# A change to a kernel

A Trainium2 kernel in Tile for eight cores. Each change is traced through the code before it is run; then its result is given, and at the end why.

## The inputs

From the reference program:

~~~python
kernel_name = 'mk_conv_seq_d2_conv_nchw64_dc40f8'
~~~

The reference program's inputs, by name, type and shape, before any split over the cores:

~~~text
x: bfloat16 [4, 64, 80, 80]
L0_conv_mask: bfloat16 [1, 1, 80, 80]
L1_conv_mask: bfloat16 [1, 1, 80, 80]
~~~

## The kernel

This version passes the check below.

~~~python
import numpy as np
import concourse.bass as bass
import concourse.tile as tile
from concourse import mybir
BF = mybir.dt.bfloat16
F32 = mybir.dt.float32
ACTF = mybir.ActivationFunctionType
ALU = mybir.AluOpType
AX = mybir.AxisListType
PSUM = bass.MemoryType.PSUM
W = 41
M0 = 42
FL = 1856
NT = 13
SC = 10.0
ESC = 1e-4
GRP = [list(range(8))]
def input_shard_spec():
    return {"x": ("core_a", None, None, None)}
def _tables():
    ident = np.eye(128, dtype=np.float32)
    offs = [dy * W + dx for dy in (-1, 0, 1) for dx in (-1, 0, 1)]
    band = np.zeros((3, 128, 128), np.float32)
    for k in (-1, 0, 1):
        for m in range(128):
            for d in offs:
                r = m + d - 128 * k
                if 0 <= r < 128:
                    band[k + 1, r, m] = 1.0
    valid = np.zeros((128, 14), np.float32)
    for t in range(14):
        for p in range(128):
            l = 128 * t + p
            y, x = divmod(l, W)
            valid[p, t] = 0.0 if (y < 40 and x < 40) else -30000.0
    flag = np.ones((8, 128), np.float32)
    flag[3] = 0.0
    flag[7] = 0.0
    return ident, band, valid, flag
def kernel(tc, ins, outs):
    nc = tc.nc
    x = ins["x"]
    out = outs[0]
    ident_np, band_np, valid_np, flag_np = _tables()
    cst = np.concatenate([ident_np, band_np[0], band_np[1], band_np[2], np.full((128, 128), 0.125, np.float32), valid_np], axis=1)
    d_cst = nc.inline_tensor(cst.astype(np.float32))
    d_flag = nc.inline_tensor(flag_np.reshape(8 * 128, 1))
    pid = nc.partition_id()
    q = pid % 4
    g4 = nc.s_assert_within((pid // 4) * 4, 0, 4)
    with tc.tile_pool(name="const", bufs=1) as cp, \
         tc.tile_pool(name="big", bufs=2) as bp, \
         tc.tile_pool(name="img", bufs=1) as ip, \
         tc.tile_pool(name="small", bufs=2) as sp, \
         tc.tile_pool(name="pg", bufs=3, space=PSUM) as pg, \
         tc.tile_pool(name="po", bufs=1, space=PSUM) as po, \
         tc.tile_pool(name="pm", bufs=2, space=PSUM) as pm:
        C = cp.tile([128, 654], F32, name="C")
        nc.gpsimd.dma_start(C[:], d_cst[:])
        flag = cp.tile([128, 1], F32, name="flag")
        nc.gpsimd.dma_start(flag[:], d_flag[bass.ds(pid * 128, 128), :])
        identF = C[:, 0:128]
        bandF = [C[:, 128 * (k + 1):128 * (k + 2)] for k in range(3)]
        eighth = C[:, 512:640]
        vbias = C[:, 640:654]
        identB = cp.tile([128, 128], BF, name="identB")
        nc.vector.tensor_copy(identB[:], identF)
        ones32 = cp.tile([128, 32], BF, name="ones32")
        nc.vector.memset(ones32[:], 1.0)
        half = cp.tile([128, 14], F32, name="half")
        nc.vector.memset(half[:], 0.5)
        def rows41(ap, r0, n):
            return ap[:, M0 + W * r0: M0 + W * (r0 + n)].rearrange("p (a b) -> p a b", b=W)
        def unit(PB, u):
            Fa = bp.tile([128, FL], BF, name="Fa")
            Fb = bp.tile([128, FL], BF, name="Fb")
            Fc = bp.tile([67, FL], BF, name="Fc")
            Fd = bp.tile([67, FL], BF, name="Fd")
            f = PB[1][0:64]
            nc.gpsimd.memset(Fa[64:128, FL - 64:FL], 0.0)
            nc.gpsimd.memset(Fb[64:128, FL - 64:FL], 0.0)
            nc.gpsimd.memset(Fc[64:67, :], 0.0)
            nc.gpsimd.memset(Fd[64:67, :], 0.0)
            nc.sync.dma_start(Fa[0:64, :], f)
            nc.sync.dma_start(Fa[64:128, 0:FL - 1], PB[1][0:64, 1:FL])
            nc.sync.dma_start(Fb[0:64, :], f)
            nc.sync.dma_start(Fb[64:128, 0:FL - W], PB[1][0:64, W:FL])
            nc.sync.dma_start(Fc[0:64, :], f)
            nc.sync.dma_start(Fd[0:64, :], f)
            bT = bp.tile([128, 14, 2, 128], BF, name="bT")
            for v in (1, 0):
                for h in range(2):
                    pt = pm.tile([128, 8, 128], BF, name="pt", tag="pm")
                    lo, hi = 8 * h, min(14, 8 * h + 8)
                    for t in range(lo, hi):
                        nc.tensor.transpose(pt[:, t - lo, :], PB[v][:, M0 + 128 * t:M0 + 128 * t + 128], identB[:])
                    nc.vector.tensor_copy(bT[:, lo:hi, v, :], pt[:, 0:hi - lo, :])
            C2 = sp.tile([128, 16], F32, name="C2")
            nc.vector.memset(C2[:], 0.0)
            sq = sp.tile([128, 14, 64], F32, name="sq")
            nc.vector.tensor_tensor(sq[:], bT[:, :, 1, 0:64], bT[:, :, 1, 0:64], op=ALU.mult)
            nc.vector.reduce_sum(C2[:, 1:15], sq[:], axis=AX.X)
            pn = pm.tile([128, 512], F32, name="pn", tag="pm")
            for k in range(3):
                nc.tensor.matmul(pn[:, 0:14], bandF[k], C2[:, k:k + 14], start=(k == 0), stop=(k == 2))
            n2 = sp.tile([128, 14], F32, name="n2")
            nc.vector.tensor_scalar(n2[:], pn[:, 0:14], ESC * ESC, None, op0=ALU.max)
            xn = sp.tile([128, 14], F32, name="xn")
            nc.gpsimd.tensor_tensor(xn[:], n2[:], half[:], op=ALU.pow)
            sl = sp.tile([128, 14], F32, name="sl")
            nc.vector.reciprocal(sl[:], xn[:])
            nc.vector.tensor_scalar(sl[:], sl[:], SC, None, op0=ALU.mult)
            xhl = sp.tile([128, 28], BF, name="xhl")
            nc.vector.tensor_copy(xhl[:, 0:14], xn[:])
            nc.vector.tensor_tensor(xhl[:, 14:28], xn[:], xhl[:, 0:14], op=ALU.subtract)
            xp = pm.tile([28, 1024], BF, name="xp", tag="pm")
            nc.tensor.transpose(xp[:, 0:128], xhl[:], identB[:])
            xr = sp.tile([28, 2, 128], BF, name="xr")
            nc.vector.tensor_copy(xr[:, 0, :], xp[:, 0:128])
            nc.vector.tensor_scalar(xr[:, 1, :], xp[:, 0:128], -1.0, None, op0=ALU.mult)
            o = M0 + 42
            L = FL - o
            for row, (lo, sgn, T) in enumerate([(0, 0, Fc), (0, 0, Fc), (14, 0, Fc)]):
                nc.scalar.dma_start(T[64 + row:65 + row, o:o + 1664], xr[lo:lo + 13, 0, :])
            for row, lo in enumerate([0, 14, 0]):
                nc.scalar.dma_start(Fd[64 + row:65 + row, o:o + 1664], xr[lo:lo + 13, 1, :])
                nc.scalar.dma_start(Fd[64 + row:65 + row, o + 1664:FL], xr[lo + 13:lo + 14, 1, 0:FL - o - 1664])
            A = bp.tile([128, 13, 12, 42], BF, name="A")
            nc.gpsimd.memset(A[:, :, 0, :], 0.0)
            nc.gpsimd.memset(A[:, :, :, 0:1], 0.0)
            nc.gpsimd.memset(A[:, :, :, 41:42], 0.0)
            def mv(F, K, off):
                a = F[0:K, bass.ds(q * 410 + (M0 + off), 451)]
                return a.rearrange("p (a b) -> p a b", b=W)[:, :, 0:40]
            Zp = pg.tile([128, 512], F32, name="Zp", tag="z", bufs=1)
            for t in range(NT):
                P = pg.tile([128, 512], F32, name="P")
                Pv = P[:, 0:440].rearrange("p (a b) -> p a b", b=40)
                for i, dy in enumerate((-1, 0, 1)):
                    off = dy * W - 1
                    nc.tensor.matmul(Pv, Fa[:, M0 + 128 * t + off:M0 + 128 * t + off + 128], mv(Fa, 128, off), start=(i == 0), stop=False)
                off = -W + 1
                nc.tensor.matmul(Pv, Fb[:, M0 + 128 * t + off:M0 + 128 * t + off + 128], mv(Fb, 128, off), start=False, stop=False)
                off = W + 1
                nc.tensor.matmul(Pv, Fc[:, M0 + 128 * t + off:M0 + 128 * t + off + 128], mv(Fd, 67, off), start=False, stop=True)
                nc.scalar.activation(A[:, t, 1:12, 1:41], Pv, ACTF.Exp, bias=vbias[:, t:t + 1], scale=sl[:, t:t + 1])
            for t in range(NT):
                gq = t % 4
                nc.tensor.matmul(Zp[32 * gq:32 * gq + 32, 0:440].rearrange("p (a b) -> p a b", b=40), ones32[:], A[:, t, 1:12, 1:41], start=(t < 4), stop=(t >= 9), skip_group_check=True)
            Zs = sp.tile([128, 440], F32, name="Zs")
            nc.vector.tensor_scalar(Zs[:], Zp[:, 0:440], 1e-20, None, op0=ALU.add)
            Zb = pm.tile([128, 512], F32, name="Zb", tag="pm")
            nc.tensor.matmul(Zb[:, 0:440], eighth, Zs[:], start=True, stop=True)
            R32 = sp.tile([128, 440], F32, name="R32")
            nc.vector.reciprocal(R32[:], Zb[:, 0:440])
            R = sp.tile([128, 11, 40], BF, name="R")
            nc.vector.tensor_copy(R[:].rearrange("p a b -> p (a b)"), R32[:])
            nc.vector.tensor_scalar(R[:, 10, :], R32[:, 400:440], flag[:, 0:1], None, op0=ALU.mult)
            for t in range(NT):
                nc.vector.tensor_tensor(A[:, t, 1:12, 1:41], A[:, t, 1:12, 1:41], R[:], op=ALU.mult)
            Af = A[:].rearrange("p t a b -> p t (a b)")
            B = bp.tile([128, 14, 462], BF, name="B", bufs=1)
            nc.gpsimd.memset(B[0:41, 0, :], 0.0)
            nc.gpsimd.memset(B[:, 13, :], 0.0)
            nc.sync.dma_start(B[41:128, 0:13, :], Af[0:87, :, 0:462])
            nc.sync.dma_start(B[0:41, 1:14, :], Af[87:128, :, 0:462])
            nc.vector.tensor_tensor(B[:, 0:13, :], B[:, 0:13, :], Af[:, :, 42:504], op=ALU.add)
            D = bp.tile([128, 14, 462], BF, name="D", bufs=1)
            nc.gpsimd.memset(D[0:1, 0, :], 0.0)
            nc.sync.dma_start(D[1:128, :, 1:462], B[0:127, :, 0:461])
            nc.sync.dma_start(D[0:1, 1:14, 1:462], B[127:128, 0:13, 0:461])
            nc.vector.tensor_tensor(D[:, :, 1:462], D[:, :, 1:462], B[:, :, 1:462], op=ALU.add)
            O = []
            for v in range(2):
                Ov = po.tile([128, 512], F32, name=f"O{v}")
                O.append(Ov)
                for t in range(14):
                    K = 128 if t < 13 else 17
                    nc.tensor.matmul(Ov[:, 0:451].rearrange("p (a b) -> p a b", b=W), bT[0:K, t, v, :], D[0:K, t, :].rearrange("p (a b) -> p a b", b=42)[:, :, 1:42], start=(t == 0), stop=(t == 13))
            return [o_[:, 0:451].rearrange("p (a b) -> p a b", b=W) for o_ in O]
        PBs = [[[ip.tile([128, FL], BF, name=f"PB{L}{b}{v}") for v in range(2)] for b in range(2)] for L in range(2)]
        for b in range(2):
            X = bp.tile([128, 40, 80], BF, name="X", bufs=1)
            nc.sync.dma_start(X[0:64], x[b, :, 0:80:2, :])
            nc.sync.dma_start(X[64:128], x[b, :, 1:80:2, :])
            for v in (1, 0):
                P_ = PBs[0][b][v]
                nc.gpsimd.memset(P_[:], 0.0)
                nc.vector.tensor_copy(rows41(P_[0:64], 0, 40)[:, :, (1 - v):(1 - v) + 40], X[0:64, :, (1 - v):80:2])
                nc.vector.tensor_copy(rows41(P_[64:128], 1, 40)[:, :, (1 - v):(1 - v) + 40], X[64:128, :, (1 - v):80:2])
        every = [ip.tile([128, 8, 902], BF, name=f"every{b}") for b in range(2)]
        for b in range(2):
            O = unit(PBs[0][b], b)
            PL = sp.tile([128, 2, 451], BF, name="PL")
            nc.vector.memset(PL[:], 0.0)
            for v in range(2):
                dst = PL[:, v, :].rearrange("p (a b) -> p a b", b=W)
                nc.vector.tensor_copy(dst[:, :, (1 - v):(1 - v) + 40], O[v][:, :, (1 - v):(1 - v) + 40])
            with tc.collective(replica_groups=GRP, shared_outs=[every[b][:]], sems=1) as cc:
                (recv,) = cc.sems
                inc = cc.remote_dma_broadcast_einops(every[b][:], PL[:].rearrange("p a b -> p (a b)"), remote_sem=recv, repeat="R p f -> S p R f")
                cc.wait_inc(recv, inc, acquire=[every[b][:]])
            for v in range(2):
                P_ = PBs[1][b][v]
                nc.gpsimd.memset(P_[:], 0.0)
                nc.sync.dma_start(P_[:, M0 + W:M0 + W + 1640].rearrange("p (a b) -> p a b", b=410), every[b][:, bass.ds(g4, 4), v * 451 + 41:v * 451 + 451])
                nc.sync.dma_start(P_[:, M0:M0 + W].unsqueeze(1), every[b][:, bass.ds(g4, 1), v * 451:v * 451 + 41])
                nc.vector.memset(P_[0:64, M0 + 40 * W:M0 + 41 * W], 0.0)
                nc.vector.memset(P_[64:128, M0:M0 + W], 0.0)
        ev2 = [e[:].rearrange("p r f -> p (r f)")[:, 0:7040].rearrange("p (r f) -> p r f", f=880) for e in every]
        for b in range(2):
            O = unit(PBs[1][b], 2 + b)
            Y = sp.tile([128, 11, 80], BF, name="Y")
            for v in range(2):
                nc.vector.tensor_copy(Y[:, :, (1 - v):80:2], O[v][:, :, (1 - v):(1 - v) + 40])
            with tc.collective(replica_groups=GRP, shared_outs=[ev2[b]], sems=1) as cc:
                (recv,) = cc.sems
                inc = cc.remote_dma_broadcast_einops(ev2[b], Y[:].rearrange("p a b -> p (a b)"), remote_sem=recv, repeat="R p f -> S p R f")
                cc.wait_inc(recv, inc, acquire=[ev2[b]])
            for r in range(8):
                bb, qq = 2 * (r // 4) + b, r % 4
                s = ev2[b][:, r, :].rearrange("p (a b) -> p a b", b=80)
                j0 = 0 if qq == 0 else 1
                j1 = 10 if qq == 3 else 11
                nc.sync.dma_start(out[bb, :, 20 * qq + 2 * j0:20 * qq + 2 * j1 - 1:2, :], s[0:64, j0:j1, :])
                nc.sync.dma_start(out[bb, :, 20 * qq + 1:20 * qq + 20:2, :], s[64:128, 1:11, :])
~~~

## The check

Each version is built for the chip and then run in the instruction-level simulator with its race detector on. The run must end, and the outputs must be finite and agree with the reference within bounds. A version can fail by a data race, a semaphore race, a deadlock, NaN or inf, wrong values, a read of memory that it has not written, or a refusal by the build. The simulator fills memory that was never written with NaN and refuses most reads of bytes that still belong to an earlier tile. Tile gives a tile its slot at its first write; tiles of one tag take their slots in the order in which the code first writes them, while other ready work may be reordered; a deadlock over slots is found when the kernel is built.

## Change 1, to the kernel above

~~~diff
--- before.py
+++ after.py
@@ -15,6 +15,8 @@
 SC = 10.0
 ESC = 1e-4
 GRP = [list(range(8))]
+CH = [(0, 3), (3, 6), (6, 9), (9, 11), (11, 13)]
+XO = M0 + 42
 def input_shard_spec():
     return {"x": ("core_a", None, None, None)}
 def _tables():
@@ -42,7 +44,7 @@
     x = ins["x"]
     out = outs[0]
     ident_np, band_np, valid_np, flag_np = _tables()
-    cst = np.concatenate([ident_np, band_np[0], band_np[1], band_np[2], np.full((128, 128), 0.125, np.float32), valid_np], axis=1)
+    cst = np.concatenate([ident_np, valid_np, band_np[0], band_np[1], band_np[2]], axis=1)
     d_cst = nc.inline_tensor(cst.astype(np.float32))
     d_flag = nc.inline_tensor(flag_np.reshape(8 * 128, 1))
     pid = nc.partition_id()
@@ -55,38 +57,63 @@
          tc.tile_pool(name="pg", bufs=3, space=PSUM) as pg, \
          tc.tile_pool(name="po", bufs=1, space=PSUM) as po, \
          tc.tile_pool(name="pm", bufs=2, space=PSUM) as pm:
-        C = cp.tile([128, 654], F32, name="C")
-        nc.gpsimd.dma_start(C[:], d_cst[:])
+        def rows41(ap, r0, n):
+            return ap[:, M0 + W * r0: M0 + W * (r0 + n)].rearrange("p (a b) -> p a b", b=W)
+        Xs = []
+        for b in range(2):
+            X = ip.tile([128, 40, 80], BF, name=f"X{b}")
+            nc.sync.dma_start(X[0:64], x[b, :, 0:80:2, :])
+            Xs.append(X)
+            nc.sync.dma_start(X[64:128], x[b, :, 1:80:2, :])
+        C = cp.tile([128, 526], F32, name="C")
+        nc.gpsimd.dma_start(C[:, 0:142], d_cst[:, 0:142])
+        nc.gpsimd.dma_start(C[:, 142:526], d_cst[:, 142:526])
         flag = cp.tile([128, 1], F32, name="flag")
         nc.gpsimd.dma_start(flag[:], d_flag[bass.ds(pid * 128, 128), :])
-        identF = C[:, 0:128]
-        bandF = [C[:, 128 * (k + 1):128 * (k + 2)] for k in range(3)]
-        eighth = C[:, 512:640]
-        vbias = C[:, 640:654]
+        vbias = C[:, 128:142]
+        bandF = [C[:, 142 + 128 * k:270 + 128 * k] for k in range(3)]
         identB = cp.tile([128, 128], BF, name="identB")
-        nc.vector.tensor_copy(identB[:], identF)
+        nc.vector.tensor_copy(identB[:], C[:, 0:128])
         ones32 = cp.tile([128, 32], BF, name="ones32")
         nc.vector.memset(ones32[:], 1.0)
-        half = cp.tile([128, 14], F32, name="half")
-        nc.vector.memset(half[:], 0.5)
-        def rows41(ap, r0, n):
-            return ap[:, M0 + W * r0: M0 + W * (r0 + n)].rearrange("p (a b) -> p a b", b=W)
-        def unit(PB, u):
+        eighth = cp.tile([128, 128], BF, name="eighth")
+        nc.vector.memset(eighth[:], 0.125)
+        As = [ip.tile([128, 13, 12, 42], BF, name=f"A{b}") for b in range(2)]
+        Bs = [ip.tile([128, 14, 462], BF, name=f"B{b}") for b in range(2)]
+        Ds = [ip.tile([128, 14, 462], BF, name=f"D{b}") for b in range(2)]
+        for b in range(2):
+            nc.gpsimd.memset(As[b][:, :, 0, :], 0.0)
+            nc.gpsimd.memset(As[b][:, :, :, 0:1], 0.0)
+            nc.gpsimd.memset(As[b][:, :, :, 41:42], 0.0)
+            nc.gpsimd.memset(Bs[b][0:41, 0, :], 0.0)
+            nc.gpsimd.memset(Bs[b][:, 13, :], 0.0)
+            nc.gpsimd.memset(Ds[b][0:1, 0, :], 0.0)
+        def new_PB(b):
+            PB = [ip.tile([128, FL], BF, name=f"PB{b}{v}") for v in range(2)]
+            for v in range(2):
+                P_ = PB[v]
+                nc.gpsimd.memset(P_[:, 0:M0 + W], 0.0)
+                nc.gpsimd.memset(P_[:, M0 + 40 * W:FL], 0.0)
+                c = 40 if v == 1 else 0
+                nc.gpsimd.memset(rows41(P_[:], 0, 41)[:, :, c:c + 1], 0.0)
+            return PB
+        def prep(PB):
+            s = {}
             Fa = bp.tile([128, FL], BF, name="Fa")
             Fb = bp.tile([128, FL], BF, name="Fb")
             Fc = bp.tile([67, FL], BF, name="Fc")
-            Fd = bp.tile([67, FL], BF, name="Fd")
+            Fd = bp.tile([67, 451], BF, name="Fd")
             f = PB[1][0:64]
-            nc.gpsimd.memset(Fa[64:128, FL - 64:FL], 0.0)
-            nc.gpsimd.memset(Fb[64:128, FL - 64:FL], 0.0)
-            nc.gpsimd.memset(Fc[64:67, :], 0.0)
-            nc.gpsimd.memset(Fd[64:67, :], 0.0)
-            nc.sync.dma_start(Fa[0:64, :], f)
+            nc.gpsimd.memset(Fa[64:128, FL - 2:FL], 0.0)
+            nc.gpsimd.memset(Fb[64:128, FL - 42:FL], 0.0)
+            nc.gpsimd.memset(Fc[64:67, 0:XO], 0.0)
+            nc.gpsimd.memset(Fc[64:67, XO + 1664:FL], 0.0)
+            nc.vector.tensor_copy(Fa[0:64, :], f)
             nc.sync.dma_start(Fa[64:128, 0:FL - 1], PB[1][0:64, 1:FL])
-            nc.sync.dma_start(Fb[0:64, :], f)
+            nc.vector.tensor_copy(Fb[0:64, :], f)
             nc.sync.dma_start(Fb[64:128, 0:FL - W], PB[1][0:64, W:FL])
-            nc.sync.dma_start(Fc[0:64, :], f)
-            nc.sync.dma_start(Fd[0:64, :], f)
+            nc.vector.tensor_copy(Fc[0:64, :], f)
+            nc.sync.dma_start(Fd[0:64, :], PB[1][0:64, bass.ds(q * 410 + XO, 451)])
             bT = bp.tile([128, 14, 2, 128], BF, name="bT")
             for v in (1, 0):
                 for h in range(2):
@@ -94,133 +121,169 @@
                     lo, hi = 8 * h, min(14, 8 * h + 8)
                     for t in range(lo, hi):
                         nc.tensor.transpose(pt[:, t - lo, :], PB[v][:, M0 + 128 * t:M0 + 128 * t + 128], identB[:])
-                    nc.vector.tensor_copy(bT[:, lo:hi, v, :], pt[:, 0:hi - lo, :])
-            C2 = sp.tile([128, 16], F32, name="C2")
-            nc.vector.memset(C2[:], 0.0)
-            sq = sp.tile([128, 14, 64], F32, name="sq")
-            nc.vector.tensor_tensor(sq[:], bT[:, :, 1, 0:64], bT[:, :, 1, 0:64], op=ALU.mult)
-            nc.vector.reduce_sum(C2[:, 1:15], sq[:], axis=AX.X)
-            pn = pm.tile([128, 512], F32, name="pn", tag="pm")
-            for k in range(3):
-                nc.tensor.matmul(pn[:, 0:14], bandF[k], C2[:, k:k + 14], start=(k == 0), stop=(k == 2))
-            n2 = sp.tile([128, 14], F32, name="n2")
-            nc.vector.tensor_scalar(n2[:], pn[:, 0:14], ESC * ESC, None, op0=ALU.max)
-            xn = sp.tile([128, 14], F32, name="xn")
-            nc.gpsimd.tensor_tensor(xn[:], n2[:], half[:], op=ALU.pow)
-            sl = sp.tile([128, 14], F32, name="sl")
-            nc.vector.reciprocal(sl[:], xn[:])
-            nc.vector.tensor_scalar(sl[:], sl[:], SC, None, op0=ALU.mult)
-            xhl = sp.tile([128, 28], BF, name="xhl")
-            nc.vector.tensor_copy(xhl[:, 0:14], xn[:])
-            nc.vector.tensor_tensor(xhl[:, 14:28], xn[:], xhl[:, 0:14], op=ALU.subtract)
-            xp = pm.tile([28, 1024], BF, name="xp", tag="pm")
-            nc.tensor.transpose(xp[:, 0:128], xhl[:], identB[:])
-            xr = sp.tile([28, 2, 128], BF, name="xr")
-            nc.vector.tensor_copy(xr[:, 0, :], xp[:, 0:128])
-            nc.vector.tensor_scalar(xr[:, 1, :], xp[:, 0:128], -1.0, None, op0=ALU.mult)
-            o = M0 + 42
-            L = FL - o
-            for row, (lo, sgn, T) in enumerate([(0, 0, Fc), (0, 0, Fc), (14, 0, Fc)]):
-                nc.scalar.dma_start(T[64 + row:65 + row, o:o + 1664], xr[lo:lo + 13, 0, :])
-            for row, lo in enumerate([0, 14, 0]):
-                nc.scalar.dma_start(Fd[64 + row:65 + row, o:o + 1664], xr[lo:lo + 13, 1, :])
-                nc.scalar.dma_start(Fd[64 + row:65 + row, o + 1664:FL], xr[lo + 13:lo + 14, 1, 0:FL - o - 1664])
-            A = bp.tile([128, 13, 12, 42], BF, name="A")
-            nc.gpsimd.memset(A[:, :, 0, :], 0.0)
-            nc.gpsimd.memset(A[:, :, :, 0:1], 0.0)
-            nc.gpsimd.memset(A[:, :, :, 41:42], 0.0)
-            def mv(F, K, off):
-                a = F[0:K, bass.ds(q * 410 + (M0 + off), 451)]
+                    if h == 0:
+                        nc.vector.tensor_copy(bT[:, lo:hi, v, :], pt[:, 0:hi - lo, :])
+                    else:
+                        nc.scalar.copy(bT[:, lo:hi, v, :], pt[:, 0:hi - lo, :])
+                if v == 1:
+                    C2 = sp.tile([128, 16], F32, name="C2")
+                    nc.vector.memset(C2[:], 0.0)
+                    sq = sp.tile([128, 14, 64], F32, name="sq")
+                    nc.vector.tensor_tensor(sq[:], bT[:, :, 1, 0:64], bT[:, :, 1, 0:64], op=ALU.mult)
+                    nc.vector.reduce_sum(C2[:, 1:15], sq[:], axis=AX.X)
+                    pn = pm.tile([128, 512], F32, name="pn", tag="pm")
+                    for k in range(3):
+                        nc.tensor.matmul(pn[:, 0:14], bandF[k], C2[:, k:k + 14], start=(k == 0), stop=(k == 2))
+                    n2 = sp.tile([128, 14], F32, name="n2")
+                    nc.vector.tensor_scalar(n2[:], pn[:, 0:14], ESC * ESC, None, op0=ALU.max)
+                    xn = sp.tile([128, 14], F32, name="xn")
+                    nc.scalar.activation(xn[:], n2[:], ACTF.Ln)
+                    nc.scalar.activation(xn[:], xn[:], ACTF.Exp, scale=0.5)
+                    rx = sp.tile([128, 14], F32, name="rx")
+                    nc.vector.reciprocal(rx[:], xn[:])
+                    nc.vector.tensor_tensor(rx[:], rx[:], n2[:], op=ALU.mult)
+                    nc.vector.tensor_tensor(xn[:], xn[:], rx[:], op=ALU.add)
+                    nc.vector.tensor_scalar(xn[:], xn[:], 0.5, None, op0=ALU.mult)
+                    sl = sp.tile([128, 14], F32, name="sl")
+                    nc.vector.reciprocal(sl[:], xn[:])
+                    nc.vector.tensor_scalar(sl[:], sl[:], SC, None, op0=ALU.mult)
+                    xhl = sp.tile([128, 28], BF, name="xhl")
+                    nc.vector.tensor_copy(xhl[:, 0:14], xn[:])
+                    nc.vector.tensor_tensor(xhl[:, 14:28], xn[:], xhl[:, 0:14], op=ALU.subtract)
+                    xp = pm.tile([28, 1024], BF, name="xp", tag="pm")
+                    nc.tensor.transpose(xp[:, 0:128], xhl[:], identB[:])
+                    xr = sp.tile([28, 2, 128], BF, name="xr")
+                    nc.vector.tensor_copy(xr[:, 0, :], xp[:, 0:128])
+                    nc.vector.tensor_scalar(xr[:, 1, :], xp[:, 0:128], -1.0, None, op0=ALU.mult)
+                    for row, lo in enumerate([0, 0, 14]):
+                        nc.scalar.dma_start(Fc[64 + row:65 + row, XO:XO + 1664], xr[lo:lo + 13, 0, :])
+                    Xn = sp.tile([67, 1792], BF, name="Xn")
+                    for row, lo in enumerate([0, 14, 0]):
+                        nc.scalar.dma_start(Xn[64 + row:65 + row, :], xr[lo:lo + 14, 1, :])
+                    nc.scalar.dma_start(Fd[64:67, :], Xn[64:67, bass.ds(q * 410, 451)])
+            s.update(Fa=Fa, Fb=Fb, Fc=Fc, Fd=Fd, bT=bT, sl=sl)
+            return s
+        def gram(s, A):
+            Fa, Fb, Fc, Fd, sl = s["Fa"], s["Fb"], s["Fc"], s["Fd"], s["sl"]
+            def mv(F, off):
+                a = F[:, bass.ds(q * 410 + (M0 + off), 451)]
                 return a.rearrange("p (a b) -> p a b", b=W)[:, :, 0:40]
-            Zp = pg.tile([128, 512], F32, name="Zp", tag="z", bufs=1)
             for t in range(NT):
                 P = pg.tile([128, 512], F32, name="P")
                 Pv = P[:, 0:440].rearrange("p (a b) -> p a b", b=40)
                 for i, dy in enumerate((-1, 0, 1)):
                     off = dy * W - 1
-                    nc.tensor.matmul(Pv, Fa[:, M0 + 128 * t + off:M0 + 128 * t + off + 128], mv(Fa, 128, off), start=(i == 0), stop=False)
+                    nc.tensor.matmul(Pv, Fa[:, M0 + 128 * t + off:M0 + 128 * t + off + 128], mv(Fa, off), start=(i == 0), stop=False)
                 off = -W + 1
-                nc.tensor.matmul(Pv, Fb[:, M0 + 128 * t + off:M0 + 128 * t + off + 128], mv(Fb, 128, off), start=False, stop=False)
-                off = W + 1
-                nc.tensor.matmul(Pv, Fc[:, M0 + 128 * t + off:M0 + 128 * t + off + 128], mv(Fd, 67, off), start=False, stop=True)
+                nc.tensor.matmul(Pv, Fb[:, M0 + 128 * t + off:M0 + 128 * t + off + 128], mv(Fb, off), start=False, stop=False)
+                nc.tensor.matmul(Pv, Fc[:, XO + 128 * t:XO + 128 * t + 128], Fd[:].rearrange("p (a b) -> p a b", b=W)[:, :, 0:40], start=False, stop=True)
                 nc.scalar.activation(A[:, t, 1:12, 1:41], Pv, ACTF.Exp, bias=vbias[:, t:t + 1], scale=sl[:, t:t + 1])
+        def norm(s, A, B, D):
+            Zp = pg.tile([128, 512], F32, name="Zp", tag="z", bufs=1)
             for t in range(NT):
                 gq = t % 4
                 nc.tensor.matmul(Zp[32 * gq:32 * gq + 32, 0:440].rearrange("p (a b) -> p a b", b=40), ones32[:], A[:, t, 1:12, 1:41], start=(t < 4), stop=(t >= 9), skip_group_check=True)
-            Zs = sp.tile([128, 440], F32, name="Zs")
-            nc.vector.tensor_scalar(Zs[:], Zp[:, 0:440], 1e-20, None, op0=ALU.add)
+            Zh = sp.tile([128, 440], BF, name="Zh")
+            Zl = sp.tile([128, 440], BF, name="Zl")
+            nc.vector.tensor_scalar(Zh[:], Zp[:, 0:440], 1e-20, None, op0=ALU.add)
+            nc.vector.tensor_tensor(Zl[:], Zp[:, 0:440], Zh[:], op=ALU.subtract)
             Zb = pm.tile([128, 512], F32, name="Zb", tag="pm")
-            nc.tensor.matmul(Zb[:, 0:440], eighth, Zs[:], start=True, stop=True)
-            R32 = sp.tile([128, 440], F32, name="R32")
-            nc.vector.reciprocal(R32[:], Zb[:, 0:440])
+            nc.tensor.matmul(Zb[:, 0:440], eighth[:], Zh[:], start=True, stop=False)
+            nc.tensor.matmul(Zb[:, 0:440], eighth[:], Zl[:], start=False, stop=True)
             R = sp.tile([128, 11, 40], BF, name="R")
-            nc.vector.tensor_copy(R[:].rearrange("p a b -> p (a b)"), R32[:])
-            nc.vector.tensor_scalar(R[:, 10, :], R32[:, 400:440], flag[:, 0:1], None, op0=ALU.mult)
-            for t in range(NT):
-                nc.vector.tensor_tensor(A[:, t, 1:12, 1:41], A[:, t, 1:12, 1:41], R[:], op=ALU.mult)
+            with nc.allow_low_precision("softmax normaliser in bf16 like the weights"):
+                nc.vector.reciprocal(R[:].rearrange("p a b -> p (a b)"), Zb[:, 0:440])
+            nc.vector.tensor_scalar(R[:, 10, :], R[:, 10, :], flag[:, 0:1], None, op0=ALU.mult)
             Af = A[:].rearrange("p t a b -> p t (a b)")
-            B = bp.tile([128, 14, 462], BF, name="B", bufs=1)
-            nc.gpsimd.memset(B[0:41, 0, :], 0.0)
-            nc.gpsimd.memset(B[:, 13, :], 0.0)
-            nc.sync.dma_start(B[41:128, 0:13, :], Af[0:87, :, 0:462])
-            nc.sync.dma_start(B[0:41, 1:14, :], Af[87:128, :, 0:462])
-            nc.vector.tensor_tensor(B[:, 0:13, :], B[:, 0:13, :], Af[:, :, 42:504], op=ALU.add)
-            D = bp.tile([128, 14, 462], BF, name="D", bufs=1)
-            nc.gpsimd.memset(D[0:1, 0, :], 0.0)
-            nc.sync.dma_start(D[1:128, :, 1:462], B[0:127, :, 0:461])
-            nc.sync.dma_start(D[0:1, 1:14, 1:462], B[127:128, 0:13, 0:461])
-            nc.vector.tensor_tensor(D[:, :, 1:462], D[:, :, 1:462], B[:, :, 1:462], op=ALU.add)
-            O = []
-            for v in range(2):
-                Ov = po.tile([128, 512], F32, name=f"O{v}")
-                O.append(Ov)
-                for t in range(14):
-                    K = 128 if t < 13 else 17
-                    nc.tensor.matmul(Ov[:, 0:451].rearrange("p (a b) -> p a b", b=W), bT[0:K, t, v, :], D[0:K, t, :].rearrange("p (a b) -> p a b", b=42)[:, :, 1:42], start=(t == 0), stop=(t == 13))
+            for (t0, t1) in CH:
+                for t in range(t0, t1):
+                    nc.vector.tensor_tensor(A[:, t, 1:12, 1:41], A[:, t, 1:12, 1:41], R[:], op=ALU.mult)
+                nc.sync.dma_start(B[41:128, t0:t1, :], Af[0:87, t0:t1, 0:462])
+                nc.sync.dma_start(B[0:41, t0 + 1:t1 + 1, :], Af[87:128, t0:t1, 0:462])
+            for (t0, t1) in CH:
+                nc.vector.tensor_tensor(B[:, t0:t1, :], B[:, t0:t1, :], Af[:, t0:t1, 42:504], op=ALU.add)
+                e1 = 14 if t1 == 13 else t1
+                nc.sync.dma_start(D[1:128, t0:e1, 1:462], B[0:127, t0:e1, 0:461])
+                nc.sync.dma_start(D[0:1, t0 + 1:t1 + 1, 1:462], B[127:128, t0:t1, 0:461])
+            for (t0, t1) in CH:
+                e1 = 14 if t1 == 13 else t1
+                nc.vector.tensor_tensor(D[:, t0:e1, 1:462], D[:, t0:e1, 1:462], B[:, t0:e1, 1:462], op=ALU.add)
+        def gemm2(s, D):
+            bT = s["bT"]
+            O = [po.tile([128, 512], F32, name=f"O{v}") for v in range(2)]
+            for t in range(14):
+                K = 128 if t < 13 else 17
+                for v in range(2):
+                    nc.tensor.matmul(O[v][:, 0:451].rearrange("p (a b) -> p a b", b=W), bT[0:K, t, v, :], D[0:K, t, :].rearrange("p (a b) -> p a b", b=42)[:, :, 1:42], start=(t == 0), stop=(t == 13))
             return [o_[:, 0:451].rearrange("p (a b) -> p a b", b=W) for o_ in O]
-        PBs = [[[ip.tile([128, FL], BF, name=f"PB{L}{b}{v}") for v in range(2)] for b in range(2)] for L in range(2)]
+        every = [ip.tile([128, 8, 902], BF, name=f"every{b}") for b in range(1)] * 2
+        PLs = [ip.tile([128, 2, 451], BF, name=f"PL{b}") for b in range(2)]
         for b in range(2):
-            X = bp.tile([128, 40, 80], BF, name="X", bufs=1)
-            nc.sync.dma_start(X[0:64], x[b, :, 0:80:2, :])
-            nc.sync.dma_start(X[64:128], x[b, :, 1:80:2, :])
-            for v in (1, 0):
-                P_ = PBs[0][b][v]
-                nc.gpsimd.memset(P_[:], 0.0)
-                nc.vector.tensor_copy(rows41(P_[0:64], 0, 40)[:, :, (1 - v):(1 - v) + 40], X[0:64, :, (1 - v):80:2])
-                nc.vector.tensor_copy(rows41(P_[64:128], 1, 40)[:, :, (1 - v):(1 - v) + 40], X[64:128, :, (1 - v):80:2])
-        every = [ip.tile([128, 8, 902], BF, name=f"every{b}") for b in range(2)]
-        for b in range(2):
-            O = unit(PBs[0][b], b)
-            PL = sp.tile([128, 2, 451], BF, name="PL")
-            nc.vector.memset(PL[:], 0.0)
+            nc.gpsimd.memset(PLs[b][:], 0.0)
+        def exch(O, b):
+            PL = PLs[b]
             for v in range(2):
                 dst = PL[:, v, :].rearrange("p (a b) -> p a b", b=W)
-                nc.vector.tensor_copy(dst[:, :, (1 - v):(1 - v) + 40], O[v][:, :, (1 - v):(1 - v) + 40])
+                nc.scalar.copy(dst[:, :, (1 - v):(1 - v) + 40], O[v][:, :, (1 - v):(1 - v) + 40])
             with tc.collective(replica_groups=GRP, shared_outs=[every[b][:]], sems=1) as cc:
                 (recv,) = cc.sems
                 inc = cc.remote_dma_broadcast_einops(every[b][:], PL[:].rearrange("p a b -> p (a b)"), remote_sem=recv, repeat="R p f -> S p R f")
                 cc.wait_inc(recv, inc, acquire=[every[b][:]])
-            for v in range(2):
-                P_ = PBs[1][b][v]
-                nc.gpsimd.memset(P_[:], 0.0)
+            PB = new_PB(b)
+            for v in (1, 0):
+                P_ = PB[v]
                 nc.sync.dma_start(P_[:, M0 + W:M0 + W + 1640].rearrange("p (a b) -> p a b", b=410), every[b][:, bass.ds(g4, 4), v * 451 + 41:v * 451 + 451])
                 nc.sync.dma_start(P_[:, M0:M0 + W].unsqueeze(1), every[b][:, bass.ds(g4, 1), v * 451:v * 451 + 41])
                 nc.vector.memset(P_[0:64, M0 + 40 * W:M0 + 41 * W], 0.0)
                 nc.vector.memset(P_[64:128, M0:M0 + W], 0.0)
-        ev2 = [e[:].rearrange("p r f -> p (r f)")[:, 0:7040].rearrange("p (r f) -> p r f", f=880) for e in every]
-        for b in range(2):
-            O = unit(PBs[1][b], 2 + b)
+            return PB
+        def final(O, b):
             Y = sp.tile([128, 11, 80], BF, name="Y")
             for v in range(2):
-                nc.vector.tensor_copy(Y[:, :, (1 - v):80:2], O[v][:, :, (1 - v):(1 - v) + 40])
-            with tc.collective(replica_groups=GRP, shared_outs=[ev2[b]], sems=1) as cc:
+                nc.scalar.copy(Y[:, :, (1 - v):80:2], O[v][:, :, (1 - v):(1 - v) + 40])
+            ev2 = every[b][:].rearrange("p r f -> p (r f)")[:, 0:7040].rearrange("p (r f) -> p r f", f=880)
+            with tc.collective(replica_groups=GRP, shared_outs=[ev2], sems=1) as cc:
                 (recv,) = cc.sems
-                inc = cc.remote_dma_broadcast_einops(ev2[b], Y[:].rearrange("p a b -> p (a b)"), remote_sem=recv, repeat="R p f -> S p R f")
-                cc.wait_inc(recv, inc, acquire=[ev2[b]])
+                inc = cc.remote_dma_broadcast_einops(ev2, Y[:].rearrange("p a b -> p (a b)"), remote_sem=recv, repeat="R p f -> S p R f")
+                cc.wait_inc(recv, inc, acquire=[ev2])
             for r in range(8):
                 bb, qq = 2 * (r // 4) + b, r % 4
-                s = ev2[b][:, r, :].rearrange("p (a b) -> p a b", b=80)
+                s = ev2[:, r, :].rearrange("p (a b) -> p a b", b=80)
                 j0 = 0 if qq == 0 else 1
                 j1 = 10 if qq == 3 else 11
                 nc.sync.dma_start(out[bb, :, 20 * qq + 2 * j0:20 * qq + 2 * j1 - 1:2, :], s[0:64, j0:j1, :])
                 nc.sync.dma_start(out[bb, :, 20 * qq + 1:20 * qq + 20:2, :], s[64:128, 1:11, :])
+        def load(b):
+            PB = new_PB(b)
+            X = Xs[b]
+            for v in (1, 0):
+                P_ = PB[v]
+                e1 = nc.vector if b == 0 else nc.gpsimd
+                e1.tensor_copy(rows41(P_[0:64], 0, 40)[:, :, (1 - v):(1 - v) + 40], X[0:64, :, (1 - v):80:2])
+                if v == 1 and b == 0:
+                    nc.scalar.copy(rows41(P_[64:128], 1, 40)[:, :, (1 - v):(1 - v) + 40], X[64:128, :, (1 - v):80:2])
+                else:
+                    nc.gpsimd.tensor_copy(rows41(P_[64:128], 1, 40)[:, :, (1 - v):(1 - v) + 40], X[64:128, :, (1 - v):80:2])
+            return PB
+        PB = load(0)
+        s0 = prep(PB)
+        PB = load(1)
+        gram(s0, As[0])
+        s1 = prep(PB)
+        norm(s0, As[0], Bs[0], Ds[0])
+        O = gemm2(s0, Ds[0])
+        PB0 = exch(O, 0)
+        gram(s1, As[1])
+        norm(s1, As[1], Bs[1], Ds[1])
+        s0 = prep(PB0)
+        O = gemm2(s1, Ds[1])
+        PB1 = exch(O, 1)
+        gram(s0, As[0])
+        s1 = prep(PB1)
+        norm(s0, As[0], Bs[0], Ds[0])
+        O = gemm2(s0, Ds[0])
+        final(O, 0)
+        gram(s1, As[1])
+        norm(s1, As[1], Bs[1], Ds[1])
+        O = gemm2(s1, Ds[1])
+        final(O, 1)
~~~

### Trace

1. Hunks in order.
   - New constants `CH` and `XO` (84).
   - `cst` is reordered and `C` becomes 526 columns, loaded by two DMAs.
   - `X` moves to `ip`, and `eighth` becomes BF16.
   - `As`, `Bs`, `Ds` become persistent `ip` tiles. Their border memsets run once, before any layer.
   - `new_PB` zeroes borders only, with four tags that both layers reuse.
   - `prep`: `Fd` shrinks to 451 columns, `Xn` is new, copies move between engines, and the square root becomes Ln, Exp and one Newton step.
   - `gram` is split out with the same matmuls.
   - `norm`: `Zs` (F32) becomes `Zh` and `Zl` (BF16), `R` comes from a bf16 reciprocal, and the B and D work is chunked.
   - `gemm2` interleaves v. One `every` tile serves four collectives, `PLs` is persistent, and units interleave across b.

2. Constants. 128 + 14 = 142 and 142 + 3·128 = 526, so `vbias = C[:, 128:142]` and `bandF[2] = C[:, 398:526]` match the table. 0.125 is exact in bf16. Closed.

3. Space. PSUM: `P` 3, `z` 1, `O0` and `O1` 2, `pm` 2, which is eight banks. SBUF per partition: const about 2.7 KB; `big` 2·19206 = 38.4 KB; `img` 12800 + 26208 + 25872 + 25872 + 14848 + 14432 + 3608 = 123.6 KB; `small` about 25 KB. The total is near 190 KB, below the roughly 208 KiB usable that the Trainium skill's SBUF page gives.

4. `new_PB` and `load`. Is every byte of `P_` written? For v=1, columns 0..39 hold data and c=40 is zeroed; for v=0, columns 1..40 hold data and c=0 is zeroed. Partitions 0:64 receive rows 0..39, and row 40 onward comes from `memset(P_[:, M0 + 40 * W:FL])`. Partitions 64:128 receive rows 1..40, and row 0 comes from the first memset. In `exch`, the DMAs fill rows 0..40 and the two vector memsets clear the wrong halves. Covered.

5. `Fd` and `Xn`. The old read began at `q*410 + M0 + 42`; the new DMA begins at `q * 410 + XO`, the same place. For q=3 it ends at 1230+84+451 = 1765, below 1856. `Xn[64:67, ds(q*410, 451)]` ends at 1681, below 1792, and its three rows are fully written from 14·128 elements. The row pairing (hi, hi, lo) against (hi, lo, hi) is kept. `Fc` rows 64:67 are zero up to 84, data to 1748, then zero; the last stationary slice ends at 84+1536+128 = 1748. Clean.

6. Slots. `Fa`..`bT` are written for s0, s1, s0', s1'. The third writer, `prep(PB0)`, follows `gram(s0)` and `gemm2(s0)`; the fourth follows `gemm2(s1)`. The second `PB0` follows the first `prep`. `O0` and `O1` are read by `exch` or `final` before the next `gemm2`. No cycle appears.

7. Operands. `gpsimd.tensor_copy` touches SBUF only. PSUM reads are on Scalar and Vector. `Zl` has one PSUM input and one SBUF input. Ln sees `n2` of at least 1e-8. The bf16 reciprocal is inside `allow_low_precision`. Nothing illegal is found.

8. Normaliser. Does `1e-20` still protect the reciprocal? Formerly `Zs = Zp + 1e-20` went whole into the matmul. Now `Zh = bf16(Zp + 1e-20)`, while `Zl = Zp - Zh` uses `Zp` without the addend. With Zp = 0, Zh = e (about 1e-20) and Zl = -e exactly. Then `Zb` = 0.125·128·e − 0.125·128·e = 0. The guard cancels itself, and `reciprocal` of 0 gives inf.

9. Can all four groups of a query column sum to zero? The score is `sl·(p·f − xn_l·xn_q)` = 10·xn_q·(cos − 1). A valid query has its own key with exponent near 0, so Z is about 1. On q=3, the query rows are 30..40, and row 40 lies outside the image. Its own key has `valid` = −30000, so no self term remains. Its patch holds only image row 39: 3·64 = 192 values. For inputs of unit normal scale, xn_q is about 13.9, and random keys give cos of about z/24, at most about 0.15 over 1600 keys. The best exponent is near 10·13.9·(−0.85) = −118, and exp of that is below fp32's smallest subnormal. All `A` entries are 0 and Zp = 0. A sum far below 1e-20 cancels alike, so an exponent under about −50 suffices.

10. Effect. On cores 3 and 7, `R[:, 10, :]` is inf. Then `tensor_scalar(R[:, 10, :], R[:, 10, :], flag[:, 0:1], ...)` multiplies inf by flag 0, which is NaN. The old code had 2.5e19·0 = 0 here. The NaN enters `A[:, t, 11, 1:41]`, then D and O row 10, and is broadcast by `exch`; `final` also reads row 10 from partitions 64:128 (`s[64:128, 1:11, :]`). This happens first in `norm(s0, As[0], ...)`, in the first layer.

11. Persistent B and D. Who rezeroes them for layer 2? `memset(Bs[b][0:41, 0, :])` runs once. `norm` then adds `Af` into `B[:, 0:3, :]`, including partitions 0:41 at t=0, which no DMA writes (`B[0:41, t0 + 1:...]` starts at 1). The second use therefore adds layer 2 weights to layer 1's. `D[0:1, 0, :]` is likewise stale. `B[41:128, 13, :]` stays zero, and the `A` borders are untouched by the interior multiply. This is a certain wrong-value fault, but only in layer 2.

12. `every` shared by both b. Local readers of the previous contents are the P_ DMAs and, before the last collective, the output DMAs of `final(O, 0)`, and Tile tracks those accesses on the same tile. Remote writers pass through `tc.collective` with `shared_outs`; its ready signalling lies outside the printed lines and is not judged.

13. Ranking. Step 11 is certain, and finite on its own. Step 8 depends on input scale, but for ordinary normal inputs it gives inf and then NaN in the first `norm`, before layer 2 starts. The forecast is inf or NaN from the cancelled 1e-20 guard, with wrong values as the alternative if the inputs are small.

Verdict before the run: it produces NaN or inf (chance of passing: 3 in 100).

### Result

The version produced NaN or inf.

~~~text
concourse.bass_interp.WorkerFailure: Worker process crashed during simulation: 4 (exit code 1), 8 (exit code 1)
Worker 4 raised bass_rust.NonfiniteError: R_478 has 5120 nonfinite elements, 100%
(The other workers' errors are in this exception's `raised`, and on stderr.)
~~~

## Trying a fix

Steps 8 to 10 found it: workers 4 and 8 fit cores 3 and 7, and the 5120 elements, 100%, are 128·40, the size of `R[:, 10, :]`. `Zl` must carry the 1e-20 too. Step 11's stale `B` and `D` are mended by clearing them in `norm`.

~~~diff
--- before.py
+++ after.py
@@ -86,7 +86,5 @@
             nc.gpsimd.memset(As[b][:, :, :, 0:1], 0.0)
             nc.gpsimd.memset(As[b][:, :, :, 41:42], 0.0)
-            nc.gpsimd.memset(Bs[b][0:41, 0, :], 0.0)
             nc.gpsimd.memset(Bs[b][:, 13, :], 0.0)
-            nc.gpsimd.memset(Ds[b][0:1, 0, :], 0.0)
         def new_PB(b):
             PB = [ip.tile([128, FL], BF, name=f"PB{b}{v}") for v in range(2)]
@@ -180,4 +178,6 @@
                 nc.scalar.activation(A[:, t, 1:12, 1:41], Pv, ACTF.Exp, bias=vbias[:, t:t + 1], scale=sl[:, t:t + 1])
         def norm(s, A, B, D):
+            nc.gpsimd.memset(B[0:41, 0, :], 0.0)
+            nc.gpsimd.memset(D[0:1, 0, :], 0.0)
             Zp = pg.tile([128, 512], F32, name="Zp", tag="z", bufs=1)
             for t in range(NT):
@@ -188,4 +188,5 @@
             nc.vector.tensor_scalar(Zh[:], Zp[:, 0:440], 1e-20, None, op0=ALU.add)
             nc.vector.tensor_tensor(Zl[:], Zp[:, 0:440], Zh[:], op=ALU.subtract)
+            nc.vector.tensor_scalar(Zl[:], Zl[:], 1e-20, None, op0=ALU.add)
             Zb = pm.tile([128, 512], F32, name="Zb", tag="pm")
             nc.tensor.matmul(Zb[:, 0:440], eighth[:], Zh[:], start=True, stop=False)
~~~

With Zp = 0, `Zh` plus `Zl` is now about 1e-20, so `Zb` is about 1.6e-19, its reciprocal is finite and flag 0 gives 0. Each `norm` clears the two strips that no DMA writes, after the previous readers. No tile or byte is added. The main risk is a later fault that the NaN hid, such as a race over the shared `every`, or a numeric bound; both look less likely than a pass. Chance of passing: 80 in 100.

The patched version passed the check.

The run confirms that the two mends together pass; neither was tested alone, and the patched version was not run on a chip. The patch cures both faults. It gives up the one-time clearing of two strips, now cleared in each `norm`. Adding 1e-20 to `Zb` after its matmuls is another place. The `flag` line reads those 5120 elements of `R[:, 10, :]`.

## Why change 1 failed

The rule is plain arithmetic in the code: the high and low parts must add up to the guarded sum. The first kernel was protected by one F32 `Zs` that carried the 1e-20 whole into the matmul.

The second fault has its own rule: a strip that is added into, and that no DMA rewrites, must be cleared before each use. The first kernel did so in every `unit`.

On a chip the same arithmetic harms: NaN in `A[:, t, 11, 1:41]` passes to row 10 of `D` and `O`, and partitions 64:128 of that row are output row 79. This takes 1/0 as inf there; not run.

The trace in hindsight. The forecast was right. Step 8 decided it, with steps 9 and 10 supplying the zero sum and the flag.

Step 10 is false in "2.5e19·0": `Zb` was 0.125·128·1e-20 = 1.6e-19, so the reciprocal is 6.25e18.

Step 9 is false in "under about −50 suffices": exp(−50) is 1.9e-22, while bf16 spacing near 1e-20 is 5.3e-23, so that sum survives as nonzero. Step 9 also counts 192 values for every query of row 40: columns 0 and 39 have 2·64 = 128, so their best exponent is near 10·11.3·(−0.85) = −96, which fp32 can still hold as a subnormal, though it is under half of the smallest bf16 subnormal (9.2e-41), so the BF16 tile `A` would round it to 0. A somewhat larger exponent could leave a `Zp` there that is not exactly 0, but it would be far below 1e-20 and cancel alike.

Step 11's second fault is real by the code: `B` and `D` kept layer 1 data. No run shows it alone, since the failing version stopped at the first fault and the patched version clears both strips in each `norm`.

Step 12 rested on left-out signalling; the patched version keeps the shared `every` and passed. The first result fits a `Zb` of zero on the check's inputs; the message names `R`, not `Zb`.

To carry over. When an F32 value with an added guard is split into bf16 high and low parts, check that the two parts add up to the guarded sum, and evaluate the split at zero, above all where a zero mask later multiplies the reciprocal. When a tile becomes persistent, check which cleared bytes are added into and by what they are cleared again before the next use.
